# A change to a kernel

A Trainium2 kernel in raw Bass. Each change is traced through the code before it is run; then its result is given, and at the end why.

## The inputs

The reference program's inputs, by name, type and shape:

~~~text
r_dense_features: float32 [2048, 128]
ids: int32 [2048, 26]
tbl_0: float32 [1250, 128]
tbl_1: float32 [1250, 128]
tbl_2: float32 [1000, 128]
tbl_3: float32 [125000, 128]
tbl_4: float32 [12500, 128]
tbl_5: float32 [1000, 128]
tbl_6: float32 [1250, 128]
tbl_7: float32 [1250, 128]
tbl_8: float32 [12500, 128]
tbl_9: float32 [1250, 128]
tbl_10: float32 [1000, 128]
tbl_11: float32 [1250, 128]
tbl_12: float32 [1000, 128]
tbl_13: float32 [1000, 128]
tbl_14: float32 [1000, 128]
tbl_15: float32 [1000, 128]
tbl_16: float32 [1250, 128]
tbl_17: float32 [1250, 128]
tbl_18: float32 [12500, 128]
tbl_19: float32 [1000, 128]
tbl_20: float32 [1250, 128]
tbl_21: float32 [12500, 128]
tbl_22: float32 [1250, 128]
tbl_23: float32 [1000, 128]
tbl_24: float32 [12500, 128]
tbl_25: float32 [1000, 128]
W_top1: float32 [607, 512]
b_top1: float32 [512]
W_top2: float32 [512, 256]
b_top2: float32 [256]
W_top3: float32 [256, 1]
~~~

## The kernel

This version passes the check below.

~~~python
from contextlib import ExitStack
import concourse.bass as bass
from concourse import mybir
F32 = mybir.dt.float32
F32R = mybir.dt.float32r
I32 = mybir.dt.int32
U32 = mybir.dt.uint32
ALU = mybir.AluOpType
ACT = mybir.ActivationFunctionType
P = 128
LOOKUP_TABLES = [2, 5, 10, 12, 13, 14, 15, 19]
ROWS = 45
def build(nc, aps, out):
    ids = aps["ids"]
    B, NTAB = ids.shape
    D = aps["r_dense_features"].shape[1]
    assert D == P
    F = NTAB + 1
    NA = F - 1
    H1 = aps["W_top1"].shape[1]
    H2 = aps["W_top2"].shape[1]
    PAIRS = F * (F - 1) // 2
    TILE = P
    T = 4
    RS = T * TILE
    HALF = RS // 2
    NB = B // RS
    NTILE = B // TILE
    NL = len(LOOKUP_TABLES)
    GATHER_TABLES = [f for f in range(NTAB) if f not in LOOKUP_TABLES]
    NG = len(GATHER_TABLES)
    VP = 125
    KT = aps[f"tbl_{LOOKUP_TABLES[0]}"].shape[0] // VP
    assert all(aps[f"tbl_{f}"].shape[0] == VP * KT for f in LOOKUP_TABLES)
    VP16 = VP // 16 * 16
    CH = 2
    KC = KT // CH
    QUAD = 4
    QW = 32
    NI = HALF // QUAD
    GROUPS_STEP = 8
    STEPS = NI // GROUPS_STEP
    TSTEPS = STEPS // 2
    PER_BANK = 4
    K_PAIR = [(k, min(P, PAIRS - k)) for k in range(0, PAIRS, P)]
    KX = len(K_PAIR)
    NU = 4
    COUPLES_OF = [range(NA // 2 * b // NU, NA // 2 * (b + 1) // NU) for b in range(NU)]
    assert max(len(c) for c in COUPLES_OF) <= 4
    PAIR0 = [F * a - a * (a + 1) // 2 for a in range(F)]
    FEAT = [0] + [f + 1 for f in GATHER_TABLES]
    XGROUPS = [list(range(g, min(g + 4, len(FEAT)))) for g in range(0, len(FEAT), 4)]
    NX = len(XGROUPS)
    RING = 3
    WARM_UP = 16
    assert (NL, NX, TSTEPS, H1 // P, H2 // P) == (8, 5, 4, 4, 2)
    def stages():
        def rows(r, t, *groups):
            for g in groups:
                yield "rows", r, t, g
        def layer(stage, H, *blocks):
            for n in blocks:
                yield stage, H // 2, H % 2, n
        every = range(NX)
        for r in range(NB):
            A, B = 2 * r - 2, 2 * r - 1
            yield "lookup", r, 0, 0
            if r:
                yield from layer("layer2", A, 0, 1)
            yield "lookup", r, 1, 0
            if r:
                yield from layer("layer3", A, 0)
                yield from layer("unblock", B, *range(NU))
            yield "lookup", r, 2, 0
            yield "lookup", r, 3, 0
            if r:
                yield from layer("pairs", B, *range(len(K_PAIR)))
            yield "lookup", r, 4, 0
            if r:
                yield from layer("layer1", B, 0, 1)
            yield "lookup", r, 5, 0
            if r:
                yield from layer("layer1", B, 2, 3)
            yield from rows(r, 0, *every)
            yield "lookup", r, 6, 0
            if r:
                yield from layer("layer2", B, 0, 1)
            yield "lookup", r, 7, 0
            if r:
                yield from layer("layer3", B, 0)
            yield from rows(r, 1, 0)
            for s in range(TSTEPS):
                yield "products", r, 0, s
                if s < 3:
                    yield from rows(r, 1, s + 1)
            yield from rows(r, 1, 4)
            for s in range(TSTEPS):
                yield "products", r, 1, s
                yield from rows(r, 2, s)
            yield from rows(r, 2, 4)
            A, B = 2 * r, 2 * r + 1
            yield from layer("unblock", A, *range(NU))
            if r < NB - 1:
                for s in range(TSTEPS):
                    yield "products", r, 2, s
                    if s == 2:
                        yield from layer("pairs", A, *range(len(K_PAIR)))
                    yield from rows(r, 3, s)
                yield from rows(r, 3, 4)
                for s in range(TSTEPS):
                    yield "products", r, 3, s
                    yield from layer("layer1", A, s)
            else:
                for s in range(TSTEPS):
                    yield "products", r, 2, s
                    if s == 2:
                        yield from layer("pairs", A, *range(len(K_PAIR)))
                yield from layer("layer1", A, *range(H1 // P))
                yield from layer("layer2", A, 0, 1)
                yield from layer("layer3", A, 0)
                yield from rows(r, 3, *every)
                for s in range(TSTEPS):
                    yield "products", r, 3, s
                yield from layer("unblock", B, *range(NU))
                yield from layer("pairs", B, *range(len(K_PAIR)))
                yield from layer("layer1", B, *range(H1 // P))
                yield from layer("layer2", B, 0, 1)
                yield from layer("layer3", B, 0)
    RING_STAGES = ("rows", "lookup", "unblock", "pairs", "layer1", "layer2", "layer3")
    USE = {}
    for stage in stages():
        if stage[0] in RING_STAGES:
            USE[stage] = len(USE)
    def filled(*stage):
        return USE[stage] + 1
    with ExitStack() as ctx:
        def sb(name, shape, dt=F32):
            return ctx.enter_context(nc.sbuf_tensor(name, shape, dt))
        def sem(name):
            return ctx.enter_context(nc.semaphore(name))
        ident = sb("ident", [P, P])
        ids_all = sb("ids_all", [P, NTILE, NTAB], I32)
        ids_round_i = sb("ids_round_i", [NTAB, RS], I32)
        ids_round = sb("ids_round", [NTAB, RS], F32R)
        pick = sb("pick", [NTAB, NTAB], F32R)
        vrow_i = sb("vrow_i", [VP, KT], I32)
        vrow = sb("vrow", [VP, KT])
        table_hi = sb("table_hi", [VP, NL, KT, D], F32R)
        table_lo = sb("table_lo", [VP, NL, KT, D], F32R)
        onehot = sb("onehot", [VP, CH, KC, RS], F32R)
        rows = sb("rows", [P, ROWS, D])
        dense = sb("dense", [P, 2, D])
        XT = sb("xt", [D, RS, QW])
        A = sb("A", [P, NA, NI])
        pairs = sb("pairs", [NI, QUAD, PAIRS])
        x = sb("x", [P, KX, HALF])
        h1 = sb("h1", [P, H1 // P, HALF])
        h2 = sb("h2", [P, H2 // P, HALF])
        w1 = sb("w1", [P, 1 + KX, H1])
        w2 = sb("w2", [P, H1 // P, H2])
        w3 = sb("w3", [P, H2 // P])
        b1 = sb("b1", [P, H1 // P])
        b2 = sb("b2", [P, H2 // P])
        early_a = A[:].rearrange("p a g -> p (a g)")
        y_row = pairs[0:1].rearrange("p j x -> p (j x)")[:, 0:HALF]
        W = KT * D
        h1_flat, w1_flat, w2_flat = (t[:].rearrange("p k s -> p (k s)") for t in (h1, w1, w2))
        assert ROWS - 2 * NG >= KT
        late_rows = rows[:, 2 * NG:2 * NG + KT, :].rearrange("p k d -> p (k d)")
        raw_places = [h1_flat[:, 0:W], early_a[:, 0:W], w1_flat[:, 0:W], w1_flat[:, W:2 * W], w2_flat[:, 0:W], late_rows]
        NRAW = len(raw_places)
        raw = [raw_places[m % NRAW][0:VP].rearrange("p (k d) -> p k d", k=KT) for m in range(NL)]
        w1_again = w2_flat[:, 0:H1]
        ring = ctx.enter_context(nc.psum_tensor("ring", [P, RING, 512], F32))
        idb = ctx.enter_context(nc.psum_tensor("idb", [P, RS], F32))
        gram = ctx.enter_context(nc.psum_tensor("gram", [P, 2, 2, 512], F32))
        ids_landed = sem("ids_landed")
        ids_round_landed = sem("ids_round_landed")
        ids_round_ready = sem("ids_round_ready")
        pick_ready = sem("pick_ready")
        idb_ready = sem("idb_ready")
        rows_landed = [sem(f"rows_landed{q}") for q in range(3)]
        dense_landed = [sem(f"dense_landed{q}") for q in range(2)]
        raw_landed = [sem(f"raw_landed{m}") for m in range(NL)]
        w1_landed = sem("w1_landed")
        weights_landed = sem("weights_landed")
        const_ready = sem("const_ready")
        vrow_ready = sem("vrow_ready")
        pads_cleared = sem("pads_cleared")
        hi_ready = sem("hi_ready")
        lo_ready = sem("lo_ready")
        w1_ready = sem("w1_ready")
        onehot_ready = sem("onehot_ready")
        first_chunk_used = sem("first_chunk_used")
        ring_filled = sem("ring_filled")
        ring_emptied = sem("ring_emptied")
        gram_ready = sem("gram_ready")
        gram_act = sem("gram_act")
        gram_dve = sem("gram_dve")
        y_stored = sem("y_stored")
        block = ctx.enter_context(nc.Block())
        def xt_features(t):
            return XT[:, t * TILE:(t + 1) * TILE, :].rearrange("d s f -> d f s")
        def dense_of(h):
            return XT[:, h * HALF:(h + 1) * HALF, 0].rearrange("d (i j) -> d j i", j=QUAD)
        def product_views(t, s, j):
            g0 = (t % 2 * TSTEPS + s) * GROUPS_STEP
            dst = A[QW * j:QW * (j + 1), :, g0:g0 + GROUPS_STEP].rearrange("b a (u g) -> b u g a", g=PER_BANK)
            src = gram[QW * j:QW * (j + 1), s % 2, :, 0:PER_BANK * QUAD * NA].rearrange(
                "b u (g x) -> b u g x", g=PER_BANK)[:, :, :, NA * j:NA * (j + 1)]
            return dst, src
        def step_index(r, t, s):
            return (r * T + t) * TSTEPS + s
        @block.sync
        def _(sp):
            def load_ids_round(r):
                if r:
                    sp.wait_ge(ids_round_ready, r)
                sp.dma_start(ids_round_i[:], aps["ids_t"][:, r * RS:(r + 1) * RS]).then_inc(ids_round_landed, 16)
            def load_raw(m):
                if m >= NRAW:
                    sp.wait_ge(lo_ready, m - NRAW + 1)
                src = aps[f"tbl_{LOOKUP_TABLES[m]}"].rearrange("(p k) d -> p k d", k=KT)
                for part in (slice(0, VP16), slice(VP16, VP)):
                    sp.dma_start(raw[m][part], src[part]).then_inc(raw_landed[m], 16)
            def load_dense(k):
                if k >= 2:
                    sp.wait_ge(ring_filled, filled("rows", (k - 2) // T, (k - 2) % T, 0))
                sp.dma_start(dense[:, k % 2], aps["r_dense_features"][k * TILE:(k + 1) * TILE, :]).then_inc(
                    dense_landed[k % 2], 16)
            sp.dma_start(ids_all[:], ids.rearrange("(t p) f -> p t f", p=P)).then_inc(ids_landed, 16)
            load_ids_round(0)
            for m in range(NL):
                load_raw(m)
                if m == 3:
                    load_dense(0)
            load_dense(1)
            load_ids_round(1)
            W1, W2 = aps["W_top1"], aps["W_top2"]
            sp.wait_ge(lo_ready, NL)
            sp.dma_start(w1[:, 0], W1[0:D, :]).then_inc(w1_landed, 16)
            sp.dma_start(w1_again, W1[D + PAIRS:2 * D + PAIRS, :]).then_inc(w1_landed, 16)
            for k, (k0, w) in enumerate(K_PAIR):
                sp.dma_start(w1[0:w, 1 + k], W1[D + k0:D + k0 + w, :]).then_inc(weights_landed, 16)
            with nc.allow_non_contiguous_dma(reason="biases and W3: a few hundred single values, once"):
                sp.dma_start(w3[:], aps["W_top3"].rearrange("(k p) o -> p (k o)", p=P)).then_inc(weights_landed, 16)
                sp.dma_start(b1[:], aps["b_top1"].rearrange("(n p) -> p n", p=P)).then_inc(weights_landed, 16)
                sp.dma_start(b2[:], aps["b_top2"].rearrange("(n p) -> p n", p=P)).then_inc(weights_landed, 16)
            sp.wait_ge(w1_ready, 1)
            sp.dma_start(w2[:], W2.rearrange("(k p) n -> p k n", p=P)).then_inc(weights_landed, 16)
            for k in range(2, NTILE):
                load_dense(k)
                if k % T == 2 and 1 < k // T + 1 < NB:
                    load_ids_round(k // T + 1)
        @block.gpsimd
        def _(pool):
            def gathers(k):
                for g, f in enumerate(GATHER_TABLES):
                    i = k * NG + g
                    if i >= ROWS and (g == 0 or group_of(i - ROWS) != group_of(i - ROWS - 1) or i == ROWS):
                        pool.wait_ge(ring_filled, filled("rows", *group_of(i - ROWS)))
                    if i == 2 * NG:
                        pool.wait_ge(lo_ready, NRAW)
                    pool.indirect_dma_start(
                        rows[:, i % ROWS, :], None, aps[f"tbl_{f}"],
                        bass.IndirectOffsetOnAxis(ap=ids_all[:, k, f:f + 1].bitcast(U32), axis=0),
                    ).then_inc(rows_landed[k % 3], 16)
            def group_of(i):
                k, g = divmod(i, NG)
                return k // T, k % T, (1 + g) // 4
            pool.iota(vrow_i[:], pattern=[[1, KT]], base=0, channel_multiplier=KT).then_inc(const_ready, 1)
            pool.memset(ident[:], 0.0).then_inc(const_ready, 1)
            pool.wait_ge(const_ready, 2)
            pool.affine_select(out=ident[:], in_=ident[:], compare_op=ALU.not_equal, fill=1.0, base=0,
                               pattern=[[-1, P]], channel_multiplier=1).then_inc(const_ready, 1)
            pool.wait_ge(ids_landed, 16)
            for k in range(NTILE):
                gathers(k)
        @block.tensor
        def _(pe):
            def claim(*stage):
                n = USE[stage]
                if n >= RING:
                    pe.wait_ge(ring_emptied, n - RING + 1)
                return ring[:, n % RING, :]
            def spread_ids(r, m):
                u = r * NL + m
                if m == 0:
                    pe.wait_ge(ids_round_ready, r + 1)
                if u:
                    pe.wait_ge(onehot_ready, CH * u)
                f = LOOKUP_TABLES[m]
                pe.matmul(idb[:], pick[:, f:f + 1].to_broadcast([NTAB, P]), ids_round[:], start=True,
                          stop=True).then_inc(idb_ready, 1)
            def lookup(r, m):
                ps = claim("lookup", r, m, 0)
                u = r * NL + m
                if r == 0:
                    pe.wait_ge(lo_ready, m + 1)
                for c in range(CH):
                    pe.wait_ge(onehot_ready, CH * u + c + 1)
                    for k in range(KC):
                        for part in (table_hi, table_lo):
                            last = pe.matmul(ps, part[:, m, c * KC + k, :], onehot[:, c, k, :],
                                             start=(c == 0 and k == 0 and part is table_hi),
                                             stop=(c == CH - 1 and k == KC - 1 and part is table_lo))
                        if c == CH - 1 and k == 0 and m + 1 < NL:
                            spread_ids(r, m + 1)
                    last.then_inc(first_chunk_used if c == 0 else ring_filled, 1)
            def transpose_rows(r, t, g):
                k = r * T + t
                if g == 0:
                    pe.wait_ge(dense_landed[k % 2], 16 * (k // 2 + 1))
                    pe.wait_ge(rows_landed[k % 3], 16 * NG * (k // 3 + 1))
                ps = claim("rows", r, t, g)
                for i, row in enumerate(XGROUPS[g]):
                    src = rows[:, (k * NG + row - 1) % ROWS, :] if row else dense[:, k % 2, :]
                    last = pe.transpose(ps[:, i * P:(i + 1) * P], src, ident[:])
                last.then_inc(ring_filled, 1)
            def products(r, t, s):
                n = step_index(r, t, s)
                if s == 0:
                    pe.wait_ge(ring_emptied, max(filled("rows", r, t, NX - 1), filled("lookup", r, NL - 1, 0)))
                if n >= 2:
                    pe.wait_ge(gram_act, n - 1)
                    pe.wait_ge(gram_dve, n - 1)
                for g in range(GROUPS_STEP):
                    col = (g % PER_BANK) * QUAD * NA
                    s0 = t * TILE + (s * GROUPS_STEP + g) * QUAD
                    four = XT[:, s0:s0 + QUAD, :].rearrange("d j f -> d (j f)")
                    last = pe.matmul(gram[:, s % 2, g // PER_BANK, col:col + QUAD * NA], four, XT[:, s0:s0 + QUAD, 0:NA],
                                     start=True, stop=True)
                last.then_inc(gram_ready, 1)
            def unblock(r, h, b):
                if b == 0:
                    n = step_index(r, 2 * h + 1, TSTEPS - 1) + 1
                    pe.wait_ge(gram_act, n)
                    pe.wait_ge(gram_dve, n)
                ps = claim("unblock", r, h, b)
                for i, u in enumerate(COUPLES_OF[b]):
                    couple = A[:, 2 * u:2 * u + 2, :].rearrange("p a g -> p (a g)")
                    last = pe.transpose(ps[:, i * P:(i + 1) * P], couple, ident[:])
                last.then_inc(ring_filled, 1)
            def transpose_pairs(r, h, k):
                if k == 0:
                    pe.wait_ge(ring_emptied, filled("unblock", r, h, NU - 1))
                k0, w = K_PAIR[k]
                ps = claim("pairs", r, h, k)
                for j in range(QUAD):
                    last = pe.transpose(ps[0:w, j * NI:(j + 1) * NI], pairs[:, j, k0:k0 + w], ident[0:NI, 0:NI])
                last.then_inc(ring_filled, 1)
            def layer1(r, h, n):
                if n == 0:
                    if r + h == 0:
                        pe.wait_ge(w1_ready, 1)
                        pe.wait_ge(weights_landed, 16 * N_WEIGHTS)
                    pe.wait_ge(ring_emptied, filled("pairs", r, h, len(K_PAIR) - 1))
                ps = claim("layer1", r, h, n)[:, 0:HALF]
                pe.matmul(ps.rearrange("p (j i) -> p j i", j=QUAD), w1[:, 0, n * P:(n + 1) * P], dense_of(h),
                          start=True, stop=False)
                for k, (k0, w) in enumerate(K_PAIR):
                    last = pe.matmul(ps, w1[0:w, 1 + k, n * P:(n + 1) * P], x[0:w, k, :], start=False, stop=(k == KX - 1))
                last.then_inc(ring_filled, 1)
            def layer2(r, h, n):
                if n == 0:
                    pe.wait_ge(ring_emptied, filled("layer1", r, h, H1 // P - 1))
                ps = claim("layer2", r, h, n)
                for k in range(H1 // P):
                    last = pe.matmul(ps[:, 0:HALF], w2[:, k, n * P:(n + 1) * P], h1[:, k, :], start=(k == 0),
                                     stop=(k == H1 // P - 1))
                last.then_inc(ring_filled, 1)
            def layer3(r, h):
                pe.wait_ge(ring_emptied, filled("layer2", r, h, H2 // P - 1))
                ps = claim("layer3", r, h, 0)
                for k in range(H2 // P):
                    last = pe.matmul(ps[0:1, 0:HALF], w3[:, k:k + 1], h2[:, k, :], start=(k == 0),
                                     stop=(k == H2 // P - 1))
                last.then_inc(ring_filled, 1)
            pe.wait_ge(const_ready, 3)
            for _ in range(WARM_UP):
                pe.transpose(gram[:, 0, 0, 0:P], ident[:], ident[:])
            pe.wait_ge(pads_cleared, 1)
            pe.wait_ge(pick_ready, 1)
            spread_ids(0, 0)
            for stage, r, a, n in stages():
                if stage == "products" and a == 2 and n == 0 and r + 1 < NB:
                    spread_ids(r + 1, 0)
                if stage == "lookup":
                    lookup(r, a)
                elif stage == "rows":
                    transpose_rows(r, a, n)
                elif stage == "products":
                    products(r, a, n)
                elif stage == "unblock":
                    unblock(r, a, n)
                elif stage == "pairs":
                    transpose_pairs(r, a, n)
                elif stage == "layer1":
                    layer1(r, a, n)
                elif stage == "layer2":
                    layer2(r, a, n)
                elif stage == "layer3":
                    layer3(r, a)
        @block.scalar
        def _(act):
            def bank(*stage):
                act.wait_ge(ring_filled, filled(*stage))
                return ring[:, USE[stage] % RING, :]
            def upper_part(m):
                act.wait_ge(raw_landed[m], 32)
                act.copy(table_hi[:, m], raw[m]).then_inc(hi_ready, 1)
            def store_lookup(r, m):
                f = LOOKUP_TABLES[m] + 1
                ps = bank("lookup", r, m, 0)
                act.copy(XT[:, :, f], ps).then_inc(ring_emptied, 1)
            def runs(slots):
                i = 0
                while i < len(slots):
                    n = 1
                    while i + n < len(slots) and slots[i + n] - slots[i + n - 1] == slots[min(i + 1, len(slots) - 1)] - slots[i]:
                        n += 1
                    yield i, slots[i], (slots[i + 1] - slots[i] if n > 1 else 1), n
                    i += n
            def store_rows(r, t, g):
                ps = bank("rows", r, t, g)
                for i, f0, step, n in runs([FEAT[row] for row in XGROUPS[g]]):
                    last = act.copy(xt_features(t)[:, f0:f0 + step * (n - 1) + 1:step],
                                    ps[:, i * P:(i + n) * P].rearrange("d (f s) -> d f s", f=n))
                last.then_inc(ring_emptied, 1)
            def store_products(r, t, s):
                act.wait_ge(gram_ready, step_index(r, t, s) + 1)
                act.copy(*product_views(t, s, 3)).then_inc(gram_act, 1)
            def store_unblocked(r, h, b):
                if b == 0 and 2 * r + h:
                    act.wait_ge(y_stored, 16 * (2 * r + h))
                ps = bank("unblock", r, h, b)
                for i, u in enumerate(COUPLES_OF[b]):
                    for a, p0 in ((2 * u, 0), (2 * u + 1, NI)):
                        n = NA - a
                        blk = ps[p0:p0 + NI, i * P:(i + 1) * P].rearrange("p (j b) -> p j b", j=QUAD)
                        last = act.copy(pairs[:, :, PAIR0[a]:PAIR0[a] + n], blk[:, :, a + 1:F])
                last.then_inc(ring_emptied, 1)
            def store_pairs(r, h, k):
                w = K_PAIR[k][1]
                ps = bank("pairs", r, h, k)
                act.copy(x[0:w, k, :], ps[0:w, 0:HALF]).then_inc(ring_emptied, 1)
            def store_layer(stage, r, h, n, h_next, bias):
                ps = bank(stage, r, h, n)
                act.activation(h_next[:, n, :], ps[:, 0:HALF], ACT.Relu, bias=bias[:, n:n + 1]).then_inc(ring_emptied, 1)
            def store_y(r, h):
                ps = bank("layer3", r, h, 0)
                act.copy(y_row.rearrange("o (i j) -> o j i", j=QUAD),
                         ps[0:1, 0:HALF].rearrange("o (j i) -> o j i", j=QUAD)).then_inc(ring_emptied, 1)
                act.wait_ge(ring_emptied, filled("layer3", r, h, 0))
                first = r * RS + h * HALF
                act.dma_start(out[first:first + HALF, :].rearrange("s o -> o s"), y_row).then_inc(y_stored, 16)
            act.wait_ge(const_ready, 3)
            act.copy(x[:, 0, 0:P], ident[:])
            act.wait_ge(pads_cleared, 1)
            upper_part(0)
            upper_part(1)
            for stage, r, a, n in stages():
                if stage == "lookup":
                    if r == 0 and a + 2 < NL:
                        upper_part(a + 2)
                    store_lookup(r, a)
                elif stage == "rows":
                    store_rows(r, a, n)
                elif stage == "products":
                    store_products(r, a, n)
                elif stage == "unblock":
                    store_unblocked(r, a, n)
                elif stage == "pairs":
                    store_pairs(r, a, n)
                elif stage == "layer1":
                    store_layer(stage, r, a, n, h1, b1)
                elif stage == "layer2":
                    store_layer(stage, r, a, n, h2, b2)
                elif stage == "layer3":
                    store_y(r, a)
            act.wait_ge(y_stored, 16 * 2 * NB)
        @block.vector
        def _(dve):
            def lower_part(m):
                dve.wait_ge(hi_ready, m + 1)
                dve.tensor_tensor(table_lo[:, m], raw[m], table_hi[:, m].bitcast(F32), ALU.subtract).then_inc(lo_ready, 1)
            def one_hot(r, m, chunks=range(CH)):
                u = r * NL + m
                dve.wait_ge(idb_ready, u + 1)
                for c in chunks:
                    if u:
                        if c == 0:
                            dve.wait_ge(first_chunk_used, u)
                        else:
                            dve.wait_ge(ring_filled, filled("lookup", (u - 1) // NL, (u - 1) % NL, 0))
                    dve.tensor_tensor(onehot[:, c], idb[0:VP].unsqueeze(1).to_broadcast([VP, KC, RS]),
                                      vrow[:, c * KC:(c + 1) * KC].unsqueeze(2).to_broadcast([VP, KC, RS]),
                                      ALU.is_equal).then_inc(onehot_ready, 1)
            def ids_of_round(r):
                dve.wait_ge(ids_round_landed, 16 * (r + 1))
                if r:
                    dve.wait_ge(idb_ready, NL * r)
                dve.tensor_copy(ids_round[:], ids_round_i[:]).then_inc(ids_round_ready, 1)
            def store_products(r, t, s):
                dve.wait_ge(gram_ready, step_index(r, t, s) + 1)
                dve.tensor_copy(*product_views(t, s, 0))
                dve.tensor_copy(*product_views(t, s, 1))
                dve.tensor_copy(*product_views(t, s, 2)).then_inc(gram_dve, 1)
            dve.memset(XT[:, :, F:QW], 0.0).then_inc(pads_cleared, 1)
            dve.wait_ge(const_ready, 1)
            dve.tensor_copy(vrow[:], vrow_i[:]).then_inc(vrow_ready, 1)
            dve.wait_ge(const_ready, 3)
            dve.tensor_copy(pick[:], ident[0:NTAB, 0:NTAB]).then_inc(pick_ready, 1)
            ids_of_round(0)
            dve.wait_ge(vrow_ready, 1)
            one_hot(0, 0)
            lower_part(0)
            for stage, r, a, n in stages():
                if stage == "lookup" and a + 1 < NL:
                    if r == 0:
                        lower_part(a + 1)
                    one_hot(r, a + 1)
                elif stage == "lookup" and r == 0:
                    dve.wait_ge(w1_landed, 32)
                    dve.tensor_tensor(w1[:, 0], w1[:, 0], w1_again, ALU.add).then_inc(w1_ready, 1)
                    ids_of_round(1)
                elif stage == "lookup" and r + 1 < NB:
                    ids_of_round(r + 1)
                elif stage == "products":
                    store_products(r, a, n)
                    if r + 1 < NB and a >= 2 and n == 1:
                        one_hot(r + 1, 0, [a - 2])
N_WEIGHTS = 7
_OUTS = [((2048, 1), 'float32')]
_INS = (["r_dense_features", "ids"] + [f"tbl_{i}" for i in range(26)]
        + ["W_top1", "b_top1", "W_top2", "b_top2", "W_top3"])
def kernel(**inputs):
    import numpy as np
    import concourse.bacc as bacc
    from concourse import mybir as mb
    from concourse.bass_utils import run_bass_kernel_spmd
    nc = bacc.Bacc("TRN2", target_bir_lowering=False, num_devices=1)
    arrays, aps = {}, {}
    laid_out = {name: inputs[name] for name in _INS}
    laid_out["ids_t"] = np.asarray(inputs["ids"]).T
    for name in laid_out:
        a = np.ascontiguousarray(laid_out[name])
        arrays[f"in_{name}"] = a
        aps[name] = nc.dram_tensor(f"in_{name}", a.shape, mb.dt.from_np(a.dtype), kind="ExternalInput").ap()
    shape, dtype = _OUTS[0]
    out = nc.dram_tensor("out_y", shape, mb.dt.from_np(np.dtype(dtype)), kind="ExternalOutput").ap()
    build(nc, aps, out)
    r = run_bass_kernel_spmd(nc, [arrays], core_ids=[0])
    return r.results[0]["out_y"]
~~~

## The check

Each version is built for the chip and then run in the instruction-level simulator with its race detector on. The run must end, and the outputs must be finite and agree with the reference within bounds. A version can fail by a data race, a semaphore race, a deadlock, NaN or inf, wrong values, a read of memory that it has not written, or a refusal by the build. The simulator fills memory that was never written with NaN and refuses most reads of bytes that still belong to an earlier tile. The race detector takes semaphore waits and drains, with what follows from them, as order. Queue order serves between TensorE's matmuls and transposes, except in the row-tile case below; on another engine it does not order a compute instruction's write after an earlier compute instruction's read, whatever the distance. It also counts as data races, when nothing orders them, two engines on one PSUM bank and 32-partition quadrant, reads included; two matmuls from different row tiles of one tiling mode into one bank and quadrant; and two Pool instructions in which different Q7 cores both read or both write the same 16 partitions, the cores being counted from each operand's start partition. A wait on an engine's compute instruction covers its earlier compute instructions. Most reads of SBUF or PSUM bytes last written under another tensor's name are refused, padding included.

## Change 1, to the kernel above

~~~diff
--- before.py
+++ after.py
@@ -8,8 +8,9 @@
 ALU = mybir.AluOpType
 ACT = mybir.ActivationFunctionType
 P = 128
-LOOKUP_TABLES = [2, 5, 10, 12, 13, 14, 15, 19]
-ROWS = 45
+LOOKUP_TABLES = [2, 5, 10, 12, 13, 14, 15, 19, 23, 25]
+ROWS = 32
+GROUPS = (0, 6, 11)
 def build(nc, aps, out):
     ids = aps["ids"]
     B, NTAB = ids.shape
@@ -33,7 +34,8 @@
     KT = aps[f"tbl_{LOOKUP_TABLES[0]}"].shape[0] // VP
     assert all(aps[f"tbl_{f}"].shape[0] == VP * KT for f in LOOKUP_TABLES)
     VP16 = VP // 16 * 16
-    CH = 2
+    CH = 4
+    SLOTS = 2
     KC = KT // CH
     QUAD = 4
     QW = 32
@@ -53,7 +55,7 @@
     NX = len(XGROUPS)
     RING = 3
     WARM_UP = 16
-    assert (NL, NX, TSTEPS, H1 // P, H2 // P) == (8, 5, 4, 4, 2)
+    assert (NL, NX, TSTEPS, H1 // P, H2 // P) == (10, 5, 4, 4, 2)
     def stages():
         def rows(r, t, *groups):
             for g in groups:
@@ -64,28 +66,26 @@
         every = range(NX)
         for r in range(NB):
             A, B = 2 * r - 2, 2 * r - 1
-            yield "lookup", r, 0, 0
-            if r:
-                yield from layer("layer2", A, 0, 1)
-            yield "lookup", r, 1, 0
-            if r:
-                yield from layer("layer3", A, 0)
-                yield from layer("unblock", B, *range(NU))
-            yield "lookup", r, 2, 0
-            yield "lookup", r, 3, 0
-            if r:
-                yield from layer("pairs", B, *range(len(K_PAIR)))
-            yield "lookup", r, 4, 0
-            if r:
-                yield from layer("layer1", B, 0, 1)
-            yield "lookup", r, 5, 0
-            if r:
-                yield from layer("layer1", B, 2, 3)
-            yield from rows(r, 0, *every)
-            yield "lookup", r, 6, 0
-            if r:
-                yield from layer("layer2", B, 0, 1)
-            yield "lookup", r, 7, 0
+            for m in range(NL):
+                yield "lookup", r, m, 0
+                if m == 4:
+                    yield from rows(r, 0, 0)
+                elif m >= 7:
+                    yield from rows(r, 0, *[(1,), (2,), (3, 4)][m - 7])
+                if r == 0:
+                    continue
+                if m in (0, 1):
+                    yield from layer("layer2", A, m)
+                if m == 2:
+                    yield from layer("layer3", A, 0)
+                if m == 3:
+                    yield from layer("unblock", B, *range(NU))
+                if m == 4:
+                    yield from layer("pairs", B, *range(len(K_PAIR)))
+                if m in (5, 6, 7):
+                    yield from layer("layer1", B, *[(0,), (1, 2), (3,)][m - 5])
+                if m in (8, 9):
+                    yield from layer("layer2", B, m - 8)
             if r:
                 yield from layer("layer3", B, 0)
             yield from rows(r, 1, 0)
@@ -140,19 +140,20 @@
             return ctx.enter_context(nc.semaphore(name))
         ident = sb("ident", [P, P])
         ids_all = sb("ids_all", [P, NTILE, NTAB], I32)
-        ids_round_i = sb("ids_round_i", [NTAB, RS], I32)
         ids_round = sb("ids_round", [NTAB, RS], F32R)
         pick = sb("pick", [NTAB, NTAB], F32R)
         vrow_i = sb("vrow_i", [VP, KT], I32)
         vrow = sb("vrow", [VP, KT])
         table_hi = sb("table_hi", [VP, NL, KT, D], F32R)
         table_lo = sb("table_lo", [VP, NL, KT, D], F32R)
-        onehot = sb("onehot", [VP, CH, KC, RS], F32R)
+        onehot = sb("onehot", [VP, SLOTS, KC, RS], F32R)
         rows = sb("rows", [P, ROWS, D])
         dense = sb("dense", [P, 2, D])
         XT = sb("xt", [D, RS, QW])
         A = sb("A", [P, NA, NI])
-        pairs = sb("pairs", [NI, QUAD, PAIRS])
+        pairs_and_ids = sb("pairs_and_ids", [NI + NTAB, QUAD, PAIRS])
+        pairs = pairs_and_ids[0:NI]
+        ids_round_i = pairs_and_ids[NI:].rearrange("p j x -> p (j x)")[:, 0:RS].bitcast(I32)
         x = sb("x", [P, KX, HALF])
         h1 = sb("h1", [P, H1 // P, HALF])
         h2 = sb("h2", [P, H2 // P, HALF])
@@ -165,9 +166,10 @@
         y_row = pairs[0:1].rearrange("p j x -> p (j x)")[:, 0:HALF]
         W = KT * D
         h1_flat, w1_flat, w2_flat = (t[:].rearrange("p k s -> p (k s)") for t in (h1, w1, w2))
-        assert ROWS - 2 * NG >= KT
-        late_rows = rows[:, 2 * NG:2 * NG + KT, :].rearrange("p k d -> p (k d)")
-        raw_places = [h1_flat[:, 0:W], early_a[:, 0:W], w1_flat[:, 0:W], w1_flat[:, W:2 * W], w2_flat[:, 0:W], late_rows]
+        assert ROWS - NG >= 2 * KT
+        late_rows = rows[:, NG:NG + 2 * KT, :].rearrange("p k d -> p (k d)")
+        raw_places = [h1_flat[:, 0:W], early_a[:, 0:W], w1_flat[:, 0:W], w1_flat[:, W:2 * W], w2_flat[:, 0:W],
+                      late_rows[:, 0:W], late_rows[:, W:2 * W]]
         NRAW = len(raw_places)
         raw = [raw_places[m % NRAW][0:VP].rearrange("p (k d) -> p k d", k=KT) for m in range(NL)]
         w1_again = w2_flat[:, 0:H1]
@@ -191,7 +193,7 @@
         lo_ready = sem("lo_ready")
         w1_ready = sem("w1_ready")
         onehot_ready = sem("onehot_ready")
-        first_chunk_used = sem("first_chunk_used")
+        chunk_used = sem("chunk_used")
         ring_filled = sem("ring_filled")
         ring_emptied = sem("ring_emptied")
         gram_ready = sem("gram_ready")
@@ -216,7 +218,7 @@
             def load_ids_round(r):
                 if r:
                     sp.wait_ge(ids_round_ready, r)
-                sp.dma_start(ids_round_i[:], aps["ids_t"][:, r * RS:(r + 1) * RS]).then_inc(ids_round_landed, 16)
+                sp.dma_start(ids_round_i, aps["ids_t"][:, r * RS:(r + 1) * RS]).then_inc(ids_round_landed, 16)
             def load_raw(m):
                 if m >= NRAW:
                     sp.wait_ge(lo_ready, m - NRAW + 1)
@@ -259,8 +261,11 @@
                     i = k * NG + g
                     if i >= ROWS and (g == 0 or group_of(i - ROWS) != group_of(i - ROWS - 1) or i == ROWS):
                         pool.wait_ge(ring_filled, filled("rows", *group_of(i - ROWS)))
-                    if i == 2 * NG:
+                    if i == NG:
                         pool.wait_ge(lo_ready, NRAW)
+                    if i and g in GROUPS:
+                        q, n = (k, g) if g else (k - 1, NG)
+                        pool.wait_ge(rows_landed[q % 3], 16 * (q // 3 * NG + n))
                     pool.indirect_dma_start(
                         rows[:, i % ROWS, :], None, aps[f"tbl_{f}"],
                         bass.IndirectOffsetOnAxis(ap=ids_all[:, k, f:f + 1].bitcast(U32), axis=0),
@@ -301,12 +306,12 @@
                     pe.wait_ge(onehot_ready, CH * u + c + 1)
                     for k in range(KC):
                         for part in (table_hi, table_lo):
-                            last = pe.matmul(ps, part[:, m, c * KC + k, :], onehot[:, c, k, :],
+                            last = pe.matmul(ps, part[:, m, c * KC + k, :], onehot[:, c % SLOTS, k, :],
                                              start=(c == 0 and k == 0 and part is table_hi),
                                              stop=(c == CH - 1 and k == KC - 1 and part is table_lo))
                         if c == CH - 1 and k == 0 and m + 1 < NL:
                             spread_ids(r, m + 1)
-                    last.then_inc(first_chunk_used if c == 0 else ring_filled, 1)
+                    last.then_inc(chunk_used if c < CH - 1 else ring_filled, 1)
             def transpose_rows(r, t, g):
                 k = r * T + t
                 if g == 0:
@@ -484,23 +489,23 @@
             def lower_part(m):
                 dve.wait_ge(hi_ready, m + 1)
                 dve.tensor_tensor(table_lo[:, m], raw[m], table_hi[:, m].bitcast(F32), ALU.subtract).then_inc(lo_ready, 1)
-            def one_hot(r, m, chunks=range(CH)):
+            def one_hot(r, m, *chunks):
                 u = r * NL + m
                 dve.wait_ge(idb_ready, u + 1)
                 for c in chunks:
-                    if u:
-                        if c == 0:
-                            dve.wait_ge(first_chunk_used, u)
-                        else:
-                            dve.wait_ge(ring_filled, filled("lookup", (u - 1) // NL, (u - 1) % NL, 0))
-                    dve.tensor_tensor(onehot[:, c], idb[0:VP].unsqueeze(1).to_broadcast([VP, KC, RS]),
+                    v, d = divmod(u * CH + c - SLOTS, CH)
+                    if v >= 0 and d < CH - 1:
+                        dve.wait_ge(chunk_used, v * (CH - 1) + d + 1)
+                    elif v >= 0:
+                        dve.wait_ge(ring_filled, filled("lookup", v // NL, v % NL, 0))
+                    dve.tensor_tensor(onehot[:, c % SLOTS], idb[0:VP].unsqueeze(1).to_broadcast([VP, KC, RS]),
                                       vrow[:, c * KC:(c + 1) * KC].unsqueeze(2).to_broadcast([VP, KC, RS]),
                                       ALU.is_equal).then_inc(onehot_ready, 1)
             def ids_of_round(r):
                 dve.wait_ge(ids_round_landed, 16 * (r + 1))
                 if r:
                     dve.wait_ge(idb_ready, NL * r)
-                dve.tensor_copy(ids_round[:], ids_round_i[:]).then_inc(ids_round_ready, 1)
+                dve.tensor_copy(ids_round[:], ids_round_i).then_inc(ids_round_ready, 1)
             def store_products(r, t, s):
                 dve.wait_ge(gram_ready, step_index(r, t, s) + 1)
                 dve.tensor_copy(*product_views(t, s, 0))
@@ -513,13 +518,15 @@
             dve.tensor_copy(pick[:], ident[0:NTAB, 0:NTAB]).then_inc(pick_ready, 1)
             ids_of_round(0)
             dve.wait_ge(vrow_ready, 1)
-            one_hot(0, 0)
+            one_hot(0, 0, 0, 1)
             lower_part(0)
             for stage, r, a, n in stages():
+                if stage == "lookup":
+                    one_hot(r, a, 2, 3)
                 if stage == "lookup" and a + 1 < NL:
                     if r == 0:
                         lower_part(a + 1)
-                    one_hot(r, a + 1)
+                    one_hot(r, a + 1, 0, 1)
                 elif stage == "lookup" and r == 0:
                     dve.wait_ge(w1_landed, 32)
                     dve.tensor_tensor(w1[:, 0], w1[:, 0], w1_again, ALU.add).then_inc(w1_ready, 1)
@@ -529,7 +536,7 @@
                 elif stage == "products":
                     store_products(r, a, n)
                     if r + 1 < NB and a >= 2 and n == 1:
-                        one_hot(r + 1, 0, [a - 2])
+                        one_hot(r + 1, 0, a - 2)
 N_WEIGHTS = 7
 _OUTS = [((2048, 1), 'float32')]
 _INS = (["r_dense_features", "ids"] + [f"tbl_{i}" for i in range(26)]
~~~

### Trace

1. Hunks in order.
   - Constants: `LOOKUP_TABLES` grows to 10 (23 and 25 added), `ROWS` 45→32, new `GROUPS`. NL=10, NG=16.
   - `CH` 2→4, `SLOTS=2`, so KC=2 with KT=8. The shape assert is updated.
   - `stages()`: the order of lookup, rows and layer stages in each round, and so every ring number.
   - Buffers: `onehot` has 2 slots of 2×512; `ids_round_i` becomes partitions 64..89 of `pairs_and_ids`.
   - `raw_places`: 7 places, two of them in `rows[:,16:32]`.
   - `chunk_used` replaces `first_chunk_used`.
   - SP: `ids_round_i` is used without `[:]`.
   - Pool: `lo_ready` wait at i=16, and new waits on `rows_landed`.
   - PE: `c % SLOTS`, and the increments per chunk.
   - DVE: `one_hot(r, m, *chunks)`, its new waits and its call places.

2. Space, in bytes per partition (taking VP·KT=1000 rows).
   - ident 512, ids_all 1664, ids_round 2048, pick 104, vrow pair 64: 4392.
   - Tables 2×40960=81920: 86312. onehot 8192: 94504. rows 16384: 110888. dense 1024: 111912. XT 65536: 177448.
   - A 6656: 184104. pairs_and_ids 5616: 189720. x 3072, h1 4096, h2 2048: 198936. w1 8192, w2 4096: 211224. w3, b1, b2 32: 211256.
   - The Trainium skill's SBUF page gives about 208 KiB usable, 212992. There are about 1,500 bytes left; the old total was 211768. PSUM stays at 3+1+4 banks.

3. Shapes. GATHER has 16 tables, FEAT 17 entries, XGROUPS sizes 4,4,4,4,1, so NX=5 and the assert holds. FEAT is 0,1,2,4 / 5,7,8,9 / 10,12,17,18 / 19,21,22,23 / 25. `runs` splits them into (0..2),(4); (5,7),(8,9); (10,12),(17,18); (19,21),(22,23); (25). With 10 lookup columns, 27 features of XT are written. The row counts of tbl_23 and tbl_25 are 1000 each in the list of inputs; the assert over `LOOKUP_TABLES` depends on them.

4. `ids_round_i`. `pairs_and_ids[NI:]` is 26 partitions from 64, row 1404 words, the first 512 taken and bitcast to a 4-byte type. `pairs` is partitions 0..63 and `y_row` partition 0, so no bytes overlap. DVE has one input from partition 64. Reload: `sp.wait_ge(ids_round_ready, r)` comes after the copy that read the earlier contents. The bytes are written and read under one tensor's name.

5. Raw places. m=7 reuses h1 after lo_ready≥1, m=8 reuses A after 2, m=9 reuses w1 after 3. `lower_part` waits `hi_ready`, so lo_ready also covers the ACT read. The rows places hold m=5,6; does the gather into slots 16..31 (k=1) come too early? `if i == NG: pool.wait_ge(lo_ready, NRAW)` asks for 7, so tables 0..6 are consumed. w1 and w2 are reloaded after lo_ready≥10. A is first written by products: DVE and ACT wait `gram_ready`, and PE has waited for lo_ready 10 in lookup(0,9). That orders DVE's write after its own earlier read too.

6. `one_hot` waits, with u·4+c−2.
   - c=0: v=u−1, d=2, chunk_used≥3u. c=1: v=u−1, d=3, ring_filled for lookup v. c=2: v=u, d=0, 3u+1. c=3: d=1, 3u+2.
   - PE increments `chunk_used` for c=0,1,2: three per lookup. Chunk d of v is count 3v+d+1, as the formula has it.
   - u=0, c=0,1: v=−1, no wait; the slots are new. u=20, c=2: chunk_used≥61, after 20 lookups plus one chunk. Last, u=39, c=3: 119 of 120, chunk 1 of u=39.
   - The Trainium skill's TensorE page says MATMULs complete in program order, so a count names the right chunk.

7. Can this interleaving lock? First trip: DVE writes chunks 0,1, then `lower_part(0)`, then chunks 2,3 which need PE chunks 0,1. PE needs lo_ready 1 and onehot 1,2: already issued. PE at c=3 has onehot 4, then `spread_ids(0, 1)` needs onehot_ready≥4. DVE for u=1 waits idb_ready 2, which that spread gives after k=0. With KC=2, `last` is the k=1, table_lo matmul, so the increment follows all eight. idb is overwritten only after all four readers of u. Round change: chunks 0 and 1 of (r+1,0) come during products t=2 and t=3, and the spread precedes products(r,2,0) on PE. Chunks 2,3 come at stage lookup (r+1,0), when PE reaches it. No cycle appears.

8. ids for the next round. At lookup (1,9) DVE waits ids_round_landed 48. SP issues it after load_dense(6), which waits rows(1,0,0). That stage now follows lookup 4, ahead of lookup 9 and its one_hot, so the wait is met. For round 3, load_dense(10) waits rows(2,0,0), likewise ahead.

9. Pool waits. k=0,g=6: 96 on semaphore 0, six gathers issued, so the wait needs all. g=11: 176. k=1,g=0: q=0, 256. k=3,g=6: 16·(16+6)=352, with 256 from k=0. k=15,g=0: q=14, semaphore 2, 16·(64+16)=1280, five tiles. Could a later increment meet a wait instead? Each wait equals the sum issued so far on that semaphore, and k+3's gathers wait on rows(k+1), after PE's wait for k. PE's 16·16·(k//3+1) is that same full total.

10. Row slots. Tile k uses slots (k%2)·16+g. For k≥2 the overwrite waits at g=0,3,7,11,15, where `(1+g)//4` changes, on rows of k−2. PE reads `(k*16+row-1)%32` in group row//4, the same grouping. Gathers k need only groups of k−2, and k=0 needs no lo_ready, so rows(0,0,0) after lookup 4 can start. Dense 0 is loaded after raw 3.

11. Reordered stages. rows(r,0,0) now precedes layer1(B); does it destroy an operand? It writes XT samples 0..127, while `dense_of(1)` reads 256..511. Layer1(A), which reads half 0, ended in round r−1 on PE, and ACT's store waits `ring_filled`. Layer2(A) at m=0,1 ends before layer1(B) refills h1 at m=5..7; layer3(A) at m=2 ends before h2 is refilled at m=8,9. Layer3(A) precedes unblock(B) at m=3, whose `act.wait_ge(y_stored, 16 * (2 * r + h))` protects `y_row`. A is read at m=3 and rewritten only by later products, through `gram_ready`. PE's claims and ACT's ring reads walk the same list; layer waits at n==0 still precede later n on PE.

12. ACT in round 0: stage a runs `upper_part(a+2)` up to 9 at a=7; raw 9 needs lo_ready 3, given by stage 1. DVE's lower_part(9) at a=8 finds hi_ready 10. PE at lookup(0,9) asks lo_ready 10. The first wave does not jam.

13. Weighing. No certain or schedule-dependent fault was met. The riskiest new access is the two-slot reuse of `onehot` inside one lookup, closed by `dve.wait_ge(chunk_used, v * (CH - 1) + d + 1)`. What remains open is the narrow space margin. The forecast is a pass.

Verdict before the run: it passes the check (chance of passing: 88 in 100).

### Result

The version passed the check. It also gave the right result on a Trainium2 chip.

## Why change 1 passed

A near version deadlocked:

~~~text
DeadlockException: Deadlock detected!
simulate(): machine quiescent with 21 timeline(s) still parked — deadlock:
  Core 0: ACT waits for an instruction of its own.
  Core 0: ACT is stuck at I-3762 (EventSemaphore, just before kernel.py:446): y_stored (Sem135) is 0 and must be >= 16. ACT I-3797 (DMACopy, kernel.py:461) would add 16, but comes 29 instructions after this wait, on the same engine; 7 more instructions would
~~~

From that version to this one:

~~~diff
--- before.py
+++ after.py
@@ -77,12 +77,12 @@
                 if m in (0, 1):
                     yield from layer("layer2", A, m)
-                if m in (1, 2):
-                    yield from layer("unblock", B, *range(NU // 2 * (m - 1), NU // 2 * m))
                 if m == 2:
                     yield from layer("layer3", A, 0)
                 if m == 3:
+                    yield from layer("unblock", B, *range(NU))
+                if m == 4:
                     yield from layer("pairs", B, *range(len(K_PAIR)))
-                if m in (4, 5, 6, 7):
-                    yield from layer("layer1", B, m - 4)
+                if m in (5, 6, 7):
+                    yield from layer("layer1", B, *[(0,), (1, 2), (3,)][m - 5])
                 if m in (8, 9):
                     yield from layer("layer2", B, m - 8)
~~~

The easiest place to break was the new order in `stages()`, which PE, ACT and DVE walk. On ACT, `store_unblocked` at b=0 executes `act.wait_ge(y_stored, 16 * (2 * r + h))`, because `pairs` also holds `y_row`. Only ACT's own `store_y` adds to `y_stored`, so the `layer3` of the preceding half must come earlier in the list.

Here it does: `if m == 2:` yields `layer3` for A, and `if m == 3:` yields `unblock` for B. At r=1, B is 1, so H//2=0 and H%2=1, and the wait asks for 16. `store_y(0, 0)` has by then issued the DMA that gives 16.

The near version yielded unblock b=0,1 at m=1, and b=2,3 at m=2 ahead of `layer3`. ACT therefore stopped before the `store_y` that would release it. The message says just this: `y_stored` is 0 and must be >= 16, and ACT's own DMACopy I-3797 comes 29 instructions after the wait. The rule, from code and message, is that an in-order engine cannot wait for an increment that only a later instruction of its own issues.

The diff also shifts `pairs` and `layer1`; the message does not blame them.

The trace in hindsight. The forecast was right. Step 11 decided it: "Layer3(A) precedes unblock(B) at m=3", with the `y_stored` wait quoted. It treats that wait as protection of `y_row` and does not ask whether an earlier unblock would stop ACT on itself, which is the near version's fault.

Step 7 is false in "so the increment follows all eight": with KC=2 and two table parts, a chunk has four lookup matmuls. The conclusion about `last` stands.

Steps 2 and 3 rested on the row counts (VP·KT=1000, tables 23 and 25). The pass settles that the row-count assert holds and that the buffers fit. The chip's right result settles the two-slot `onehot` reuse for that run.

To carry over. When a shared stage list is reordered, check for each engine that every wait on a semaphore fed only by that engine's own later DMA, as `y_stored` here, still comes after the instruction that issues the DMA.
